# Six-layer stack: MoE, causal attention, quantized linear, gated scan with SwiGLU

A Trainium2 kernel in Tile, and a series of changes to it. Each change is traced through the code, then its result is given.

The kernel keeps eight batches of 512 tokens in SBUF as feature-major tiles `X[b]` of [128, 512] and applies six layers to them, each split into a `_pre` part (layernorm and set-up) and a `_main` part. `hook()` issues the next work item's `_pre` in the middle of the current `_main`, so that TensorE has work while other engines finish. Attention makes two passes for each of four head groups `r`: `maxima` finds the negated row maximum of every score row, and `weigh` recomputes the scores key-major, applies `Exp` and accumulates values together with a column of ones that gives the denominator. Matmuls write PSUM through three pools of eight banks in all, VectorE and ScalarE evacuate them, and GpSimd works only on SBUF. Tile derives every wait from the tile accesses, and tags of the pool `wk` rotate through two slots unless `bufs` says otherwise.

## The inputs

The reference program's inputs, by name, type and shape:

~~~text
L0_attn_in_features: float32 [8, 512, 128]
L0_attn_W_q: float32 [128, 128]
L0_attn_W_k: float32 [128, 128]
L0_attn_W_v: float32 [128, 128]
L0_attn_W_o: float32 [128, 128]
L0_ffn_router_w: float32 [128, 8]
L0_ffn_router_b: float32 [8]
L0_ffn_W1: float32 [8, 128, 512]
L0_ffn_b1: float32 [8, 512]
L0_ffn_W2: float32 [8, 512, 128]
L0_ffn_b2: float32 [8, 128]
L1_attn_rms_mix_w: float32 [128]
L1_attn_rms_ffn_w: float32 [128]
L1_attn_Wg: float32 [128, 128]
L1_attn_bg: float32 [128]
L1_attn_Wv: float32 [128, 128]
L1_attn_bv: float32 [128]
L1_attn_Wd: float32 [128, 128]
L1_attn_bd: float32 [128]
L1_attn_W_gate: float32 [384, 128]
L1_attn_W_up: float32 [384, 128]
L1_attn_W_out: float32 [128, 384]
L1_ffn_weight: float32 [128, 128]
L1_ffn_bias: float32 [128]
~~~

## The kernel

This version passes the check below.

~~~python
from contextlib import ExitStack
import concourse.bass as bass
import concourse.tile as tile
from concourse import mybir
from concourse.bass import ts
from concourse._compat import with_exitstack
F32 = mybir.dt.float32
BF16 = mybir.dt.bfloat16
I32 = mybir.dt.int32
AF = mybir.ActivationFunctionType
ALU = mybir.AluOpType
AX = mybir.AxisListType
PSUM = bass.MemoryType.PSUM
P = 128
S = 512
NT = S // P
NE = 8
NFC = 4
NH, DK = 16, 8
NR = 4
FB = 32
NGF = 3
C_ID, C_WT, C_MASK, C_HEAD, C_ALL = 0, 128, 160, 164, 196
V_MIX, V_FFN, V_BG, V_BV, V_BD, V_BQ = range(6)
@with_exitstack
def kernel_body(
    ctx: ExitStack,
    tc: tile.TileContext,
    x: bass.AP,
    w1: bass.AP,
    b1: bass.AP,
    w2: bass.AP,
    b2: bass.AP,
    rw: bass.AP,
    rb: bass.AP,
    wattn: bass.AP,
    wmix: bass.AP,
    wout: bass.AP,
    vecs: bass.AP,
    wq8: bass.AP,
    consts: bass.AP,
    rope: bass.AP,
    consts_bf: bass.AP,
    sel: bass.AP,
    out: bass.AP,
    stages: int = 6,
):
    nc = tc.nc
    nb = x.shape[1] // S
    scale = 1.0 / float(DK) ** 0.5
    cpool = ctx.enter_context(tc.tile_pool(name="const", bufs=1))
    xpool = ctx.enter_context(tc.tile_pool(name="xs", bufs=1))
    wk = ctx.enter_context(tc.tile_pool(name="wk", bufs=2))
    small = ctx.enter_context(tc.tile_pool(name="small", bufs=4))
    p_big = ctx.enter_context(tc.tile_pool(name="p_big", bufs=2, space=PSUM))
    p_acc = ctx.enter_context(tc.tile_pool(name="p_acc", bufs=2, space=PSUM))
    p_sm = ctx.enter_context(tc.tile_pool(name="p_sm", bufs=2, space=PSUM))
    X = []
    for b in range(nb):
        xt = xpool.tile([P, S], F32, tag=f"x{b}", name=f"x{b}")
        X.append(xt)
    def const(name, ap, dtype=F32):
        t = cpool.tile(list(ap.shape), dtype, tag=name, name=name)
        nc.sync.dma_start(out=t, in_=ap)
        return t
    nc.sync.dma_start(out=X[0], in_=x[:, ts(0, S)])
    cst = const("cst", consts)
    rw_s = const("rw_s", rw)
    rb_s = cpool.tile([P, NE], F32, tag="rb_s", name="rb_s")
    nc.sync.dma_start(out=rb_s, in_=rb.partition_broadcast(P))
    sel_s = const("sel_s", sel)
    b1_s = const("b1_s", b1)
    b2_s = const("b2_s", b2)
    w1_s, w2_s = [], []
    for e in range(NE):
        a = cpool.tile([P, NFC * P], F32, tag=f"w1_{e}", name=f"w1_{e}")
        nc.sync.dma_start(out=a, in_=w1[e])
        w1_s.append(a)
        a = cpool.tile([P, NFC, P], F32, tag=f"w2_{e}", name=f"w2_{e}")
        nc.scalar.dma_start(out=a, in_=w2[e].rearrange("(c p) d -> p c d", p=P))
        w2_s.append(a)
    for b in range(1, nb):
        nc.sync.dma_start(out=X[b], in_=x[:, ts(b, S)])
    rope_s = const("rope_s", rope)
    cbf = const("cbf", consts_bf, BF16)
    wattn_s = const("wattn_s", wattn)
    vec_s = const("vec_s", vecs)
    wq8_s = const("wq8_s", wq8)
    wmix_s = const("wmix_s", wmix)
    wout_s = const("wout_s", wout)
    cos, sin = rope_s[:, 0:S], rope_s[:, S : 2 * S]
    ident = cst[:, C_ID : C_ID + P]
    expert_rank = cst[:, C_WT : C_WT + NT * NE].rearrange("p (t e) -> p t e", e=NE)
    ident_bf, neg_nm, neg_mn = cbf[:, 0:P], cbf[:, P : 2 * P], cbf[:, 2 * P : 3 * P]
    wq_t, wqs_t, wk_t, wks_t, wv_t, wo_t = (wattn_s[:, ts(i, P)] for i in range(6))
    mean_w = cpool.tile([P, P], F32, tag="mean_w", name="mean_w")
    nc.gpsimd.memset(mean_w, 1.0 / P)
    mhalf = cpool.tile([P, NT], F32, tag="mhalf", name="mhalf")
    nc.gpsimd.memset(mhalf, -0.5)
    half_bq = cpool.tile([P, 1], F32, tag="half_bq", name="half_bq")
    nc.vector.tensor_scalar_mul(half_bq, vec_s[:, V_BQ : V_BQ + 1], 0.5)
    nstat = []
    for k in range(2):
        t = cpool.tile([P, NT, NR, P], F32, tag=f"nstat{k}", name=f"nstat{k}")
        nc.gpsimd.memset(t, 0.0)
        nstat.append(t)
    vpad = []
    for k in range(2):
        t = cpool.tile([P, NT * NH, 32], F32, tag=f"vpad{k}", name=f"vpad{k}")
        nc.gpsimd.memset(t, 0.0)
        nc.gpsimd.memset(t[:, :, DK : DK + 1], 1.0)
        vpad.append(t)
    def psum_row(name):
        return p_sm.tile([P, S], F32, tag="sm", name=name)
    def transposed(dst, src):
        nc.tensor.transpose(dst, src, ident)
    def rstd_rows(sq, eps, name):
        ms = psum_row(f"ms_{name}")
        for t in range(NT):
            nc.tensor.matmul(
                ms[:, t : t + 1], sq[:, ts(t, P)], mean_w[:, 0:1], start=True, stop=True
            )
        ve = small.tile([P, NT], F32, tag="ve", name=f"ve_{name}")
        nc.vector.tensor_scalar_add(ve, ms[:, 0:NT], eps)
        rs = small.tile([P, NT], F32, tag="rs", name=f"rs_{name}")
        nc.gpsimd.tensor_tensor(rs, ve, mhalf, ALU.pow)
        rows = psum_row(f"rr_{name}")
        for t in range(NT):
            nc.tensor.matmul(
                rows[:, ts(t, P)], rs[:, t : t + 1].to_broadcast([P, P]), ident,
                start=True, stop=True,
            )
        return rows
    def layernorm(b, name):
        mean = psum_row(f"mean_{name}")
        nc.tensor.matmul(mean, mean_w, X[b], start=True, stop=True)
        xc = wk.tile([P, S], F32, tag="xc", name=f"xc_{name}")
        nc.vector.tensor_tensor(xc, X[b], mean, ALU.subtract)
        sq = wk.tile([P, S], F32, tag="sq", name=f"sq_{name}")
        nc.scalar.activation(sq, xc, AF.Square)
        rows = rstd_rows(sq, 1e-5, name)
        u = wk.tile([P, S], F32, tag="u", name=f"u_{name}")
        nc.vector.tensor_tensor(u, xc, rows, ALU.mult)
        return u
    def bcast(t, n):
        return t.unsqueeze(2).to_broadcast([P, NT, n])
    def first_of_max(l, name):
        m = small.tile([P, NT], F32, tag="rt_m", name=f"m_{name}")
        nc.vector.tensor_reduce(m, l, AX.X, ALU.max)
        k = small.tile([P, NT, NE], F32, tag="rt_k", name=f"k_{name}")
        nc.vector.tensor_tensor(k, l, bcast(m, NE), ALU.is_equal)
        nc.vector.tensor_tensor(k, k, expert_rank, ALU.mult)
        km = small.tile([P, NT], F32, tag="rt_km", name=f"km_{name}")
        nc.vector.tensor_reduce(km, k, AX.X, ALU.max)
        oh = small.tile([P, NT, NE], F32, tag="rt_oh", name=f"oh_{name}")
        nc.vector.tensor_tensor(oh, expert_rank, bcast(km, NE), ALU.is_equal)
        return m, oh
    def moe_pre(b, s):
        name = f"{s}_{b}"
        u = layernorm(b, name)
        lp = psum_row(f"lp_{name}")
        for t in range(NT):
            nc.tensor.matmul(
                lp[:, ts(t, NE)], u[:, ts(t, P)], rw_s, start=True, stop=True
            )
        lg = small.tile([P, NT, NE], F32, tag="rt_l", name=f"lg_{name}")
        nc.vector.tensor_tensor(
            lg, lp[:, 0 : NT * NE].rearrange("p (t e) -> p t e", e=NE),
            rb_s.unsqueeze(1).to_broadcast([P, NT, NE]), ALU.add,
        )
        m1, oh1 = first_of_max(lg, f"a{name}")
        l2 = small.tile([P, NT, NE], F32, tag="rt_l", name=f"l2_{name}")
        nc.vector.scalar_tensor_tensor(l2, oh1, -3.0e38, lg, ALU.mult, ALU.add)
        m2, oh2 = first_of_max(l2, f"b{name}")
        ex = small.tile([P, NT], F32, tag="rt_e", name=f"ex_{name}")
        nc.vector.tensor_tensor(ex, m2, m1, ALU.subtract)
        nc.scalar.activation(ex, ex, AF.Exp)
        g1 = small.tile([P, NT], F32, tag="rt_g1", name=f"g1_{name}")
        nc.vector.tensor_scalar_add(g1, ex, 1.0)
        nc.vector.reciprocal(g1, g1)
        g2 = small.tile([P, NT], F32, tag="rt_g2", name=f"g2_{name}")
        nc.vector.tensor_tensor(g2, ex, g1, ALU.mult)
        nc.vector.tensor_tensor(oh1, oh1, bcast(g1, NE), ALU.mult)
        nc.vector.tensor_tensor(oh2, oh2, bcast(g2, NE), ALU.mult)
        c = small.tile([P, NT, NE], F32, tag="rt_c", name=f"c_{name}")
        nc.vector.tensor_tensor(c, oh1, oh2, ALU.add)
        cp = psum_row(f"cp_{name}")
        for t in range(NT):
            nc.tensor.matmul(
                cp[0:NE, ts(t, P)], c[:, t, :], ident, start=True, stop=True
            )
        ct = wk.tile([NE, S], F32, tag="ct", name=f"ct_{name}")
        nc.scalar.copy(ct, cp[0:NE, :])
        return u, ct
    def moe_main(b, s, state, hook):
        name = f"{s}_{b}"
        u, ct = state
        acc = p_acc.tile([P, S], F32, tag="acc", name=f"acc_{name}")
        nc.tensor.matmul(acc, b2_s, ct, start=True, stop=False)
        pend = None
        def second(e, hs):
            for fc in range(NFC):
                nc.tensor.matmul(
                    acc, w2_s[e][:, fc, :], hs[:, fc, :],
                    start=False, stop=(e == NE - 1 and fc == NFC - 1),
                )
        for e in range(NE):
            cb = psum_row(f"cb_{name}_{e}")
            nc.tensor.matmul(cb, sel_s[:, ts(e, P)], ct, start=True, stop=True)
            hs = wk.tile([P, NFC, S], F32, tag="hs", name=f"hs_{name}_{e}")
            for f2 in range(NFC // 2):
                hp = p_big.tile([P, 2, S], F32, tag="big", name=f"hp_{name}_{e}_{f2}")
                for k in range(2):
                    fc = 2 * f2 + k
                    nc.tensor.matmul(
                        hp[:, k, :], w1_s[e][:, ts(fc, P)], u, start=True, stop=True
                    )
                    hr = wk.tile([P, S], F32, tag="hr", name=f"hr_{name}_{e}_{fc}", bufs=3)
                    i = e * NFC + fc
                    nc.scalar.activation(hr, hp[:, k, :], AF.Relu, bias=b1_s[:, i : i + 1])
                    nc.vector.tensor_tensor(hs[:, fc, :], hr, cb, ALU.mult)
            if pend is not None:
                second(*pend)
            pend = (e, hs)
            if e == 2:
                hook()
        second(*pend)
        nc.vector.scalar_tensor_tensor(X[b], acc, 0.5, X[b], ALU.mult, ALU.add)
    def attn_pre(b, s):
        u = layernorm(b, f"{s}_{b}")
        def roped(w_a, w_b, n):
            pa = p_big.tile([P, 2, S], F32, tag="big", name=f"pp_{n}_{b}")
            nc.tensor.matmul(pa[:, 0, :], w_a, u, start=True, stop=True)
            nc.tensor.matmul(pa[:, 1, :], w_b, u, start=True, stop=True)
            ta = wk.tile([P, S], F32, tag=f"rope_{n}", name=f"ta_{n}_{b}")
            nc.vector.tensor_tensor(ta, pa[:, 0, :], cos, ALU.mult)
            tb = wk.tile([P, S], F32, tag="b1", name=f"tb_{n}_{b}")
            nc.vector.tensor_tensor(tb, pa[:, 1, :], sin, ALU.mult)
            nc.gpsimd.tensor_tensor(ta, ta, tb, ALU.add)
            return ta
        q, k = roped(wq_t, wqs_t, "q"), roped(wk_t, wks_t, "k")
        vp = psum_row(f"vp_{b}")
        for t in range(NT):
            nc.tensor.matmul(vp[:, ts(t, P)], u[:, ts(t, P)], wv_t, start=True, stop=True)
        v = vpad[b % 2]
        nc.scalar.copy(v[:, :, 0:DK], vp.rearrange("p (a d) -> p a d", d=DK))
        return q, k, v
    def attn_main(b, s, state, hook):
        q, kk, v = state
        ns = nstat[b % 2]
        hd = wk.tile([P, NT, P], F32, tag="hd", name=f"hd_{b}")
        hd5 = hd.rearrange("p t (j r d) -> p t j r d", j=4, r=NR)
        def maxima(r):
            c0 = DK * ((r + 1) % NR)
            qm = wk.tile([P, S], F32, tag="a4", name=f"qm_{b}_{r}")
            nc.scalar.activation(qm, q, AF.Copy, scale=cst[:, C_MASK + r : C_MASK + r + 1])
            km = []
            for j in range(4):
                c = C_HEAD + 2 * (NR * j + r)
                t = wk.tile([P, S], F32, tag=f"a{j}", name=f"km_{b}_{r}_{j}")
                nc.gpsimd.tensor_scalar(
                    t, kk, cst[:, c : c + 1], cst[:, c + 1 : c + 2], ALU.mult, ALU.add
                )
                km.append(t)
            for i in range(NT):
                n = (i + 1) * P
                for jp in range(2):
                    sc = p_big.tile([P, 2, S], F32, tag="big", name=f"sa_{b}_{r}_{i}_{jp}")
                    for k in range(2):
                        nc.tensor.matmul(
                            sc[:, k, 0:n], qm[:, ts(i, P)], km[2 * jp + k][:, 0:n],
                            start=True, stop=False,
                        )
                    for k in range(2):
                        nc.tensor.matmul(
                            sc[:, k, n - P : n], ident_bf, neg_nm, start=False, stop=True
                        )
                    at = 64 * jp + c0
                    nc.vector.tensor_reduce(
                        ns[:, i, r, at : at + 33 : 32], sc[:, :, 0:n], AX.X, ALU.max,
                        negate=True,
                    )
            st = psum_row(f"st_{b}_{r}")
            for i in range(NT):
                transposed(st[:, ts(i, P)], ns[:, i, r, :])
            qa = wk.tile([P, S], F32, tag="c0", name=f"qa_{b}_{r}")
            nc.vector.tensor_tensor(qa, qm, st, ALU.add)
            return km, qa
        def weigh(r, km, qa):
            av = p_acc.tile([P, S], F32, tag="acc", name=f"av_{b}_{r}")
            pend = []
            def values(m, jp, pm):
                n = S - m * P
                for k in range(2):
                    j = 2 * jp + k
                    nc.tensor.matmul(
                        av[32 * j : 32 * j + 32, m * P :],
                        v[:, m * NH + NR * j + r, :],
                        pm[:, k, 0:n],
                        start=(m == 0), stop=(m == NT - 1),
                    )
            for jp in range(2):
                for m in range(NT):
                    n = S - m * P
                    sc = p_big.tile([P, 2, S], F32, tag="big", name=f"sb_{b}_{r}_{jp}_{m}")
                    for k in range(2):
                        nc.tensor.matmul(
                            sc[:, k, 0:n], km[2 * jp + k][:, ts(m, P)], qa[:, m * P :],
                            start=True, stop=False,
                        )
                    for k in range(2):
                        nc.tensor.matmul(
                            sc[:, k, 0:P], ident_bf, neg_mn, start=False, stop=True
                        )
                    pm = wk.tile([P, 2, S], F32, tag="pm", name=f"pm_{b}_{r}_{jp}_{m}", bufs=4)
                    nc.scalar.activation(pm[:, :, 0:n], sc[:, :, 0:n], AF.Exp, scale=scale)
                    pend.append((m, jp, pm))
                    if len(pend) > 1:
                        values(*pend.pop(0))
            values(*pend.pop(0))
            avs = wk.tile([P, S], F32, tag="b0", name=f"avs_{b}_{r}")
            nc.scalar.copy(avs, av)
            avt = psum_row(f"avt_{b}_{r}")
            for t in range(NT):
                transposed(avt[:, ts(t, P)], avs[:, ts(t, P)])
            av4 = avt.rearrange("p (t j d) -> p t j d", t=NT, j=4)
            rd = small.tile([P, NT, 4, 1], F32, tag="rd", name=f"rd_{b}_{r}")
            nc.vector.reciprocal(rd, av4[:, :, :, DK : DK + 1])
            nc.vector.tensor_tensor(
                hd5[:, :, :, r, :], av4[:, :, :, 0:DK],
                rd.to_broadcast([P, NT, 4, DK]), ALU.mult,
            )
        pend = None
        for r in range(NR):
            km, qa = maxima(r)
            if pend is not None:
                weigh(*pend)
            pend = (r, km, qa)
            if r == 1:
                hook()
        weigh(*pend)
        hp = psum_row(f"hp_{b}")
        for t in range(NT):
            transposed(hp[:, ts(t, P)], hd[:, t, :])
        ht = wk.tile([P, S], F32, tag="b1", name=f"ht_{b}")
        nc.scalar.copy(ht, hp)
        y = psum_row(f"y_{b}")
        nc.tensor.matmul(y, wo_t, ht, start=True, stop=True)
        nc.vector.tensor_tensor(X[b], X[b], y, ALU.add)
    def quantized(src, g, name):
        am = small.tile([P, 16], F32, tag="q_am", name=f"am_{name}")[:, 0:g]
        nc.vector.tensor_reduce(am, src, AX.X, ALU.max, apply_absolute_value=True)
        sc = small.tile([P, 16], F32, tag="q_sc", name=f"sc_{name}")[:, 0:g]
        nc.vector.tensor_scalar(sc, am, 1.0 / 7.5, 1e-30, ALU.mult, ALU.max)
        rs = small.tile([P, 16], F32, tag="q_rs", name=f"rs_{name}")[:, 0:g]
        nc.vector.reciprocal(rs, sc)
        nsc = small.tile([P, 16], F32, tag="q_ns", name=f"nsc_{name}")[:, 0:g]
        nc.vector.tensor_scalar_mul(nsc, sc, -1.0)
        def work(k, dtype=F32):
            t = wk.tile([P, 16, FB], dtype, tag=f"a{k}", name=f"q{k}_{name}")
            return t[:, 0:g, :]
        def along(t):
            return t.unsqueeze(2).to_broadcast([P, g, FB])
        y = work(0)
        nc.gpsimd.tensor_tensor(y, src, along(rs), ALU.mult)
        iz, iv = work(1, I32), work(2, I32)
        nc.vector.tensor_scalar(
            iz, y.bitcast(I32), 0x7F800000, 0x7F800000, ALU.bitwise_xor, ALU.bitwise_and
        )
        nc.vector.tensor_scalar(iz, iz, 0x40000000, 0x01000000, ALU.min, ALU.add)
        nc.vector.tensor_scalar(iv, iz, -1.0, 0x7F000000, ALU.mult, ALU.add)
        z = work(3)
        nc.vector.tensor_tensor(z, y, iz.bitcast(F32), ALU.mult)
        r, d = work(4), work(5)
        big = 1.5 * 2.0**23
        nc.vector.tensor_scalar(r, z, big, big, ALU.add, ALU.subtract)
        nc.gpsimd.tensor_tensor(d, r, z, ALU.subtract)
        nc.vector.scalar_tensor_tensor(r, d, 0.5, r, ALU.is_ge, ALU.subtract)
        nc.vector.tensor_tensor(z, r, iv.bitcast(F32), ALU.mult)
        nc.gpsimd.tensor_tensor(y, z, along(nsc), ALU.mult)
        return y
    wd = quantized(wq8_s.rearrange("p (g k) -> p g k", k=FB), P // FB, "w")
    wdp = psum_row("wdp")
    transposed(wdp[:, 0:P], wd.rearrange("p g k -> p (g k)"))
    wd_t = cpool.tile([P, P], F32, tag="wd_t", name="wd_t")
    nc.scalar.copy(wd_t, wdp[:, 0:P])
    def fp6_pre(b, s):
        return layernorm(b, f"{s}_{b}")
    def fp6_main(b, s, u, hook):
        name = f"{s}_{b}"
        ut = wk.tile([P, S], F32, tag="b0", name=f"ut_{name}")
        nc.vector.transpose(ut, u)
        hook()
        xd = quantized(ut.rearrange("p (g k) -> p g k", k=FB), S // FB, name)
        xt = wk.tile([P, S], F32, tag="b1", name=f"xdt_{name}")
        nc.vector.transpose(xt, xd.rearrange("p g k -> p (g k)"))
        yp = psum_row(f"yp_{name}")
        nc.tensor.matmul(yp, wd_t, xt, start=True, stop=True)
        yh = wk.tile([P, S], F32, tag="c0", name=f"yh_{name}")
        nc.scalar.activation(yh, yp, AF.Identity, scale=0.5, bias=half_bq)
        nc.gpsimd.tensor_tensor(X[b], X[b], yh, ALU.add)
    def vec(i):
        return vec_s[:, i : i + 1]
    def rmsnorm(u, w, name):
        sq = wk.tile([P, S], F32, tag="sq", name=f"rsq_{name}")
        nc.scalar.activation(sq, u, AF.Square)
        rows = rstd_rows(sq, 1e-6, f"r{name}")
        xn = wk.tile([P, S], F32, tag="b0", name=f"xn_{name}")
        nc.vector.scalar_tensor_tensor(xn, u, w, rows, ALU.mult, ALU.mult)
        return xn
    def mix_pre(b, s):
        u = layernorm(b, f"{s}_{b}")
        return u, rmsnorm(u, vec(V_MIX), f"a{b}")
    def mix_main(b, s, state, hook):
        u, xn = state
        def gate(i, func, bias, n):
            pg = psum_row(f"pg{n}_{b}")
            nc.tensor.matmul(pg, wmix_s[:, ts(i, P)], xn, start=True, stop=True)
            t = wk.tile([P, S], F32, tag=f"a{i}", name=f"gt{n}_{b}")
            nc.scalar.activation(t, pg, func, bias=vec(bias))
            return t
        d = gate(2, AF.Sigmoid, V_BD, "d")
        g = gate(0, AF.Sigmoid, V_BG, "g")
        vv = gate(1, AF.Tanh, V_BV, "v")
        nc.vector.tensor_scalar(d, d, 0.998, 0.001, ALU.mult, ALU.add)
        nc.gpsimd.tensor_tensor(g, g, vv, ALU.mult)
        h = wk.tile([P, S], F32, tag="a3", name=f"scan_{b}")
        nc.vector.tensor_tensor_scan(h, d, g, 0.0, ALU.mult, ALU.add)
        nc.gpsimd.tensor_tensor(u, u, h, ALU.add)
        nc.gpsimd.tensor_tensor(X[b], X[b], u, ALU.add)
        hook()
        xf = rmsnorm(u, vec(V_FFN), f"b{b}")
        yo = p_acc.tile([P, S], F32, tag="acc", name=f"yo_{b}")
        for f in range(NGF):
            pg = p_big.tile([P, 2, S], F32, tag="big", name=f"gu_{b}_{f}")
            nc.tensor.matmul(pg[:, 0, :], wmix_s[:, ts(3 + f, P)], xf, start=True, stop=True)
            nc.tensor.matmul(pg[:, 1, :], wmix_s[:, ts(6 + f, P)], xf, start=True, stop=True)
            sg = wk.tile([P, S], F32, tag="a4", name=f"silu_{b}_{f}")
            nc.scalar.activation(sg, pg[:, 0, :], AF.Silu)
            nc.vector.tensor_tensor(sg, sg, pg[:, 1, :], ALU.mult)
            nc.tensor.matmul(
                yo, wout_s[:, f, :], sg, start=(f == 0), stop=(f == NGF - 1)
            )
        nc.vector.tensor_tensor(X[b], X[b], yo, ALU.add)
    layers = [
        (moe_pre, moe_main), (attn_pre, attn_main), (moe_pre, moe_main),
        (fp6_pre, fp6_main), (mix_pre, mix_main), (fp6_pre, fp6_main),
    ][:stages]
    work = [(s, b) for s in range(len(layers)) for b in range(nb)]
    states = {0: layers[0][0](0, 0)}
    for n, (s, b) in enumerate(work):
        def hook(n=n + 1):
            if n < len(work):
                s2, b2 = work[n]
                states[n] = layers[s2][0](b2, s2)
        layers[s][1](b, s, states.pop(n), hook)
        if s == len(layers) - 1:
            nc.sync.dma_start(out=out[:, ts(b, S)], in_=X[b])
def _constants():
    import ml_dtypes
    import numpy as np
    pos = np.minimum(np.arange(S), 255).astype(np.float32)
    theta = np.float32(10000.0) ** (-2.0 * np.arange(DK // 2, dtype=np.float32) / np.float32(DK))
    ang = pos[None, :] * theta.astype(np.float32)[:, None]
    p = np.arange(P)
    pair = (p % DK) // 2
    c = np.zeros((P, C_ALL), np.float32)
    sign = np.where(p % 2 == 0, -1, 1)[:, None]
    rope = np.concatenate([np.cos(ang)[pair], np.sin(ang)[pair] * sign], axis=1)
    c[:, C_ID : C_ID + P] = np.eye(P)
    c[:, C_WT : C_WT + NT * NE] = np.tile(NE - np.arange(NE), NT)
    for r in range(NR):
        c[:, C_MASK + r] = (p % 32) // DK == r
        for j in range(4):
            h = NR * j + r
            c[:, C_HEAD + 2 * h] = p // DK == h
            c[:, C_HEAD + 2 * h + 1] = p == 32 * j + DK * ((r + 1) % NR)
    bf = np.zeros((P, 3 * P), np.float32)
    bf[:, 0:P] = np.eye(P)
    bf[:, P : 2 * P] = np.where(p[None, :] > p[:, None], -(2.0**100), 0)
    bf[:, 2 * P :] = np.where(p[:, None] > p[None, :], -(2.0**100), 0)
    sel = np.zeros((NE, NE * P), np.float32)
    for e in range(NE):
        sel[e, e * P : (e + 1) * P] = 1
    return c, rope.astype(np.float32), bf.astype(ml_dtypes.bfloat16), sel
def kernel(**inputs):
    import numpy as np
    import concourse.bacc as bacc
    from concourse.bass_utils import run_bass_kernel_spmd
    a = {k: np.asarray(v) for k, v in inputs.items()}
    x = a["L0_attn_in_features"]
    nb = x.shape[0]
    swap = np.arange(P) ^ 1
    wq, wk, wv, wo = (a[f"L0_attn_W_{n}"] for n in "qkvo")
    c, rope, cbf, sel = _constants()
    vecs = ["L1_attn_rms_mix_w", "L1_attn_rms_ffn_w", "L1_attn_bg", "L1_attn_bv", "L1_attn_bd", "L1_ffn_bias"]
    mix = ["L1_attn_Wg", "L1_attn_Wv", "L1_attn_Wd", "L1_attn_W_gate", "L1_attn_W_up"]
    given = {
        "x": x.reshape(nb * S, P).T,
        "w1": a["L0_ffn_W1"],
        "b1": a["L0_ffn_b1"].reshape(NE * NFC, P).T,
        "w2": a["L0_ffn_W2"],
        "b2": a["L0_ffn_b2"],
        "rw": a["L0_ffn_router_w"],
        "rb": a["L0_ffn_router_b"],
        "wattn": np.concatenate([wq.T, wq[swap].T, wk.T, wk[swap].T, wv.T, wo.T], axis=1),
        "wmix": np.concatenate([a[n].T for n in mix], axis=1),
        "wout": a["L1_attn_W_out"].T.reshape(NGF, P, P).transpose(1, 0, 2),
        "vecs": np.stack([a[n] for n in vecs], axis=1),
        "wq8": a["L1_ffn_weight"],
        "consts": c,
        "rope": rope,
        "consts_bf": cbf,
        "sel": sel,
    }
    nc = bacc.Bacc("TRN2", target_bir_lowering=False, num_devices=1)
    arrays, args = {}, []
    for name, v in given.items():
        v = np.ascontiguousarray(v)
        arrays[f"in_{name}"] = v
        dt = mybir.dt.from_np(v.dtype)
        args.append(nc.dram_tensor(f"in_{name}", v.shape, dt, kind="ExternalInput").ap())
    args.append(nc.dram_tensor("out_x", (P, nb * S), F32, kind="ExternalOutput").ap())
    with tile.TileContext(nc) as tc:
        kernel_body(tc, *args)
    r = run_bass_kernel_spmd(nc, [arrays], core_ids=[0])
    return np.ascontiguousarray(r.results[0]["out_x"].T).reshape(nb, S, P)
~~~

## The check

Each version is built for the chip and then run in the instruction-level simulator with its race detector on. The run must end, and the outputs must be finite and agree with the reference within bounds. A version can fail by a data race (a PSUM bank conflict among them), a semaphore race, a deadlock, NaN or inf, wrong values, a read of memory that it has not written, or a refusal by the build. The simulator fills memory that was never written with NaN and refuses most reads of bytes that still belong to an earlier tile. Tile gives a tile its slot at its first write; tiles of one tag take their slots in the order in which the code first writes them, while other ready work may be reordered; a deadlock over slots is found when the kernel is built.

## Change 1, to the kernel above

~~~diff
--- before.py
+++ after.py
@@ -304,8 +304,9 @@
                     n = S - m * P
                     sc = p_big.tile([P, 2, S], F32, tag="big", name=f"sb_{b}_{r}_{jp}_{m}")
                     for k in range(2):
+                        q = slice(32 * (2 * jp + k), 32 * (2 * jp + k) + 32)
                         nc.tensor.matmul(
-                            sc[:, k, 0:n], km[2 * jp + k][:, ts(m, P)], qa[:, m * P :],
+                            sc[:, k, 0:n], km[r][q, ts(m, P)], qa[q, m * P :],
                             start=True, stop=False,
                         )
                     for k in range(2):
~~~

The change makes the score matmuls in `weigh` contract over a 32-partition slice `q` of `km[r]` and `qa` instead of all partitions of `km[2 * jp + k]` and `qa`. Two things are to be checked: whether `km[r]` holds, on partitions `q`, the keys and the row of ones for head `NR * (2 * jp + k) + r`, and whether `qa[q]` holds that head's queries and negated maximum.

The list `km` is indexed by `j`, not by `r`. `km[j]` is `kk` times the column `p // DK == h` plus the column `p == 32 * j + DK * ((r + 1) % NR)`, with `h = NR * j + r`. With DK = 8 the head's keys lie on partitions 32j + 8r to 32j + 8r + 7, so every nonzero element of `km[j]` lies in 32j to 32j + 31. `km[r]` is zero outside 32r to 32r + 31. Slice `q` starts at 32(2jp + k), so it finds keys and ones only when 2jp + k equals r.

`qa[q]` is sound. `C_MASK + r` keeps rows 8r to 8r + 7 of every 32-partition block, and `at = 64 * jp + c0` puts each negated maximum at 32j + c0.

For the other three values of 2jp + k the stationary operand is all zeros. Each unmasked score is 0, `AF.Exp` gives 1, and the head returns the plain mean of the values up to its query. Over four `r`, 12 of 16 heads are finite and wrong.

Verdict: it gives wrong values.

Result: the version gave wrong values.

~~~text
output 0 (8, 512, 128): relative error 1.151e-01 (under 2e-2 is asked for); farthest at (3, 2, 61): 1.7017301321029663 for -0.9828805327415466
~~~

## Change 2, to the kernel above

~~~diff
--- before.py
+++ after.py
@@ -20,7 +20,7 @@
 NR = 4
 FB = 32
 NGF = 3
-C_ID, C_WT, C_MASK, C_HEAD, C_ALL = 0, 128, 160, 164, 196
+C_ID, C_WT, C_MASK, C_ONE, C_ALL = 0, 128, 160, 164, 168
 V_MIX, V_FFN, V_BG, V_BV, V_BD, V_BQ = range(6)
 @with_exitstack
 def kernel_body(
@@ -232,43 +232,46 @@
             pa = p_big.tile([P, 2, S], F32, tag="big", name=f"pp_{n}_{b}")
             nc.tensor.matmul(pa[:, 0, :], w_a, u, start=True, stop=True)
             nc.tensor.matmul(pa[:, 1, :], w_b, u, start=True, stop=True)
-            ta = wk.tile([P, S], F32, tag=f"rope_{n}", name=f"ta_{n}_{b}")
+            ta = wk.tile([P, S], F32, tag="b0", name=f"ta_{n}_{b}")
             nc.vector.tensor_tensor(ta, pa[:, 0, :], cos, ALU.mult)
             tb = wk.tile([P, S], F32, tag="b1", name=f"tb_{n}_{b}")
             nc.vector.tensor_tensor(tb, pa[:, 1, :], sin, ALU.mult)
             nc.gpsimd.tensor_tensor(ta, ta, tb, ALU.add)
             return ta
         q, k = roped(wq_t, wqs_t, "q"), roped(wk_t, wks_t, "k")
+        qm, km = [], []
+        for r in range(NR):
+            sr = (r + 1) % NR
+            t = wk.tile([P, S], F32, tag=f"a{r}", name=f"qm{r}_{b}")
+            nc.scalar.activation(t, q, AF.Copy, scale=cst[:, C_MASK + r : C_MASK + r + 1])
+            qm.append(t)
+            t = wk.tile([P, S], F32, tag=f"a{NR + r}", name=f"km{r}_{b}")
+            nc.vector.tensor_scalar(
+                t, k, cst[:, C_MASK + r : C_MASK + r + 1], cst[:, C_ONE + sr : C_ONE + sr + 1],
+                ALU.mult, ALU.add,
+            )
+            km.append(t)
         vp = psum_row(f"vp_{b}")
         for t in range(NT):
             nc.tensor.matmul(vp[:, ts(t, P)], u[:, ts(t, P)], wv_t, start=True, stop=True)
         v = vpad[b % 2]
         nc.scalar.copy(v[:, :, 0:DK], vp.rearrange("p (a d) -> p a d", d=DK))
-        return q, k, v
+        return qm, km, v
     def attn_main(b, s, state, hook):
-        q, kk, v = state
+        qm, km, v = state
         ns = nstat[b % 2]
         hd = wk.tile([P, NT, P], F32, tag="hd", name=f"hd_{b}")
         hd5 = hd.rearrange("p t (j r d) -> p t j r d", j=4, r=NR)
         def maxima(r):
             c0 = DK * ((r + 1) % NR)
-            qm = wk.tile([P, S], F32, tag="a4", name=f"qm_{b}_{r}")
-            nc.scalar.activation(qm, q, AF.Copy, scale=cst[:, C_MASK + r : C_MASK + r + 1])
-            km = []
-            for j in range(4):
-                c = C_HEAD + 2 * (NR * j + r)
-                t = wk.tile([P, S], F32, tag=f"a{j}", name=f"km_{b}_{r}_{j}")
-                nc.gpsimd.tensor_scalar(
-                    t, kk, cst[:, c : c + 1], cst[:, c + 1 : c + 2], ALU.mult, ALU.add
-                )
-                km.append(t)
             for i in range(NT):
                 n = (i + 1) * P
                 for jp in range(2):
                     sc = p_big.tile([P, 2, S], F32, tag="big", name=f"sa_{b}_{r}_{i}_{jp}")
                     for k in range(2):
+                        q = slice(32 * (2 * jp + k), 32 * (2 * jp + k) + 32)
                         nc.tensor.matmul(
-                            sc[:, k, 0:n], qm[:, ts(i, P)], km[2 * jp + k][:, 0:n],
+                            sc[:, k, 0:n], qm[r][q, ts(i, P)], km[r][q, 0:n],
                             start=True, stop=False,
                         )
                     for k in range(2):
@@ -284,9 +287,9 @@
             for i in range(NT):
                 transposed(st[:, ts(i, P)], ns[:, i, r, :])
             qa = wk.tile([P, S], F32, tag="c0", name=f"qa_{b}_{r}")
-            nc.vector.tensor_tensor(qa, qm, st, ALU.add)
-            return km, qa
-        def weigh(r, km, qa):
+            nc.vector.tensor_tensor(qa, qm[r], st, ALU.add)
+            return qa
+        def weigh(r, qa):
             av = p_acc.tile([P, S], F32, tag="acc", name=f"av_{b}_{r}")
             pend = []
             def values(m, jp, pm):
@@ -304,8 +307,9 @@
                     n = S - m * P
                     sc = p_big.tile([P, 2, S], F32, tag="big", name=f"sb_{b}_{r}_{jp}_{m}")
                     for k in range(2):
+                        q = slice(32 * (2 * jp + k), 32 * (2 * jp + k) + 32)
                         nc.tensor.matmul(
-                            sc[:, k, 0:n], km[2 * jp + k][:, ts(m, P)], qa[:, m * P :],
+                            sc[:, k, 0:n], km[r][q, ts(m, P)], qa[q, m * P :],
                             start=True, stop=False,
                         )
                     for k in range(2):
@@ -332,10 +336,10 @@
             )
         pend = None
         for r in range(NR):
-            km, qa = maxima(r)
+            qa = maxima(r)
             if pend is not None:
                 weigh(*pend)
-            pend = (r, km, qa)
+            pend = (r, qa)
             if r == 1:
                 hook()
         weigh(*pend)
@@ -471,10 +475,7 @@
     c[:, C_WT : C_WT + NT * NE] = np.tile(NE - np.arange(NE), NT)
     for r in range(NR):
         c[:, C_MASK + r] = (p % 32) // DK == r
-        for j in range(4):
-            h = NR * j + r
-            c[:, C_HEAD + 2 * h] = p // DK == h
-            c[:, C_HEAD + 2 * h + 1] = p == 32 * j + DK * ((r + 1) % NR)
+        c[:, C_ONE + r] = p % 32 == DK * r
     bf = np.zeros((P, 3 * P), np.float32)
     bf[:, 0:P] = np.eye(P)
     bf[:, P : 2 * P] = np.where(p[None, :] > p[:, None], -(2.0**100), 0)
~~~

The change builds four masked `qm` and `km` tiles per batch in `attn_pre`, contracts scores over 32-partition slices, replaces `C_HEAD` by `C_ONE`, and moves the roped tiles to tag `b0`. Two things are to be checked: whether each slice of `qm[r]`, `km[r]` and `qa` holds exactly one head and its maximum row, and whether `b0` slots shared with `avs` are released before each next first write.

With DK = 8, column `C_MASK + r` keeps rows 8r to 8r + 7 of each 32-partition block, and block j of those rows is head 4j + r. `C_ONE + sr` adds 1 at row 8((r + 1) % 4), where `qm[r]` is zero, so `maxima` scores one head per slice. `at : at + 33 : 32` stores the negated maxima at 32j + c0, that same row, and `nstat` is zero in its other columns. `qa[q]` thus meets the ones once.

Within one `attn_main` the two `b0` slots are first written by `avs` of r = 0, the next batch's `q`, its `k`, then `avs` of r = 1, r = 2 and r = 3. `k` follows `avs` of r = 0, whose four transposes precede `hook()`. `avs` of r = 1 and r = 2 follow `q` and `k`, whose four scalings each stand in `attn_pre`. Every other first write follows a tile read out in an earlier call. Those scalings write `a0` to `a7`, one tile per batch in two slots, and the tile each one replaces was last read in the `maxima` or `weigh` calls of a finished batch, in the set-up call of `quantized`, or, for `wd` on `a0`, in the transpose right after that call. Every wait points backward. `a6` and `a7` add the 8 KiB that `rope_q` and `rope_k` held.

Verdict: it passes the check.

Result: the version passed the check.

## Change 3, on top of change 2

~~~diff
--- before.py
+++ after.py
@@ -232,7 +232,7 @@
             pa = p_big.tile([P, 2, S], F32, tag="big", name=f"pp_{n}_{b}")
             nc.tensor.matmul(pa[:, 0, :], w_a, u, start=True, stop=True)
             nc.tensor.matmul(pa[:, 1, :], w_b, u, start=True, stop=True)
-            ta = wk.tile([P, S], F32, tag="b0", name=f"ta_{n}_{b}")
+            ta = wk.tile([P, S], F32, tag=f"rope_{n}", name=f"ta_{n}_{b}")
             nc.vector.tensor_tensor(ta, pa[:, 0, :], cos, ALU.mult)
             tb = wk.tile([P, S], F32, tag="b1", name=f"tb_{n}_{b}")
             nc.vector.tensor_tensor(tb, pa[:, 1, :], sin, ALU.mult)
~~~

The change gives the roped `q` and `k` tiles in `attn_pre` the separate tags `rope_q` and `rope_k` in place of the shared tag `b0`. Two things are to be checked: whether the slots of the two added tags fit in SBUF beside the other tags of `wk` and the pools `const`, `xs` and `small`, and whether each `ta` slot's readers finish before its next first write.

Per partition, `const` holds 16 expert tiles of 2 KiB (32), two `nstat` and two `vpad` of 8 KiB (32), `sel_s` and `rope_s` (8), `wattn_s`, `wmix_s` and `wout_s` (9), `wq8_s`, `b2_s`, `mean_w` and `wd_t` (2), and `cbf` and `cst` (1.4): over 84.4 KiB. The eight `X` tiles take 16. The page "SBUF — State Buffer" of the Trainium skill gives about 208 KiB usable, which leaves under 107.6.

In `wk` a [P, S] tag with two slots costs 4 KiB. `xc`, `sq`, `u`, `ct`, `b0`, `b1`, `c0`, `hd` and `a0` to `a7` are 16 tags at that cost, 64 KiB. `hs` takes 16, `hr` 6 and `pm` 16, which makes 102. `rope_q` and `rope_k` add 8, for 110 KiB, which exceeds the room even before `small` is counted.

The order of readers is sound: each `ta` is read only inside its own `attn_pre`, before the next batch's `ta` is written. The pool `wk` cannot be placed, so the build refuses the kernel.

Verdict: the build refuses it.

Result: the version was refused by the build.

~~~text
ValueError: Not enough space for pool "wk" with 110 kb per partition, max_allocated=0 in MemoryType.SB. There was 107.15625 kb per partition left
  Pool allocated at kernel.py:53
  line 526, in kernel: kernel_body(tc, *args)
~~~

## Change 4, on top of change 2

~~~diff
--- before.py
+++ after.py
@@ -20,7 +20,8 @@
 NR = 4
 FB = 32
 NGF = 3
-C_ID, C_WT, C_MASK, C_ONE, C_ALL = 0, 128, 160, 164, 168
+C_COS, C_SIN, C_ID, C_WT, C_MASK, C_ONE = 0, 512, 1024, 1152, 1184, 1188
+C_ALL = 1192
 V_MIX, V_FFN, V_BG, V_BV, V_BD, V_BQ = range(6)
 @with_exitstack
 def kernel_body(
@@ -39,7 +40,6 @@
     vecs: bass.AP,
     wq8: bass.AP,
     consts: bass.AP,
-    rope: bass.AP,
     consts_bf: bass.AP,
     sel: bass.AP,
     out: bass.AP,
@@ -81,14 +81,13 @@
         w2_s.append(a)
     for b in range(1, nb):
         nc.sync.dma_start(out=X[b], in_=x[:, ts(b, S)])
-    rope_s = const("rope_s", rope)
     cbf = const("cbf", consts_bf, BF16)
     wattn_s = const("wattn_s", wattn)
     vec_s = const("vec_s", vecs)
     wq8_s = const("wq8_s", wq8)
     wmix_s = const("wmix_s", wmix)
     wout_s = const("wout_s", wout)
-    cos, sin = rope_s[:, 0:S], rope_s[:, S : 2 * S]
+    cos, sin = cst[:, C_COS : C_COS + S], cst[:, C_SIN : C_SIN + S]
     ident = cst[:, C_ID : C_ID + P]
     expert_rank = cst[:, C_WT : C_WT + NT * NE].rearrange("p (t e) -> p t e", e=NE)
     ident_bf, neg_nm, neg_mn = cbf[:, 0:P], cbf[:, P : 2 * P], cbf[:, 2 * P : 3 * P]
@@ -104,12 +103,6 @@
         t = cpool.tile([P, NT, NR, P], F32, tag=f"nstat{k}", name=f"nstat{k}")
         nc.gpsimd.memset(t, 0.0)
         nstat.append(t)
-    vpad = []
-    for k in range(2):
-        t = cpool.tile([P, NT * NH, 32], F32, tag=f"vpad{k}", name=f"vpad{k}")
-        nc.gpsimd.memset(t, 0.0)
-        nc.gpsimd.memset(t[:, :, DK : DK + 1], 1.0)
-        vpad.append(t)
     def psum_row(name):
         return p_sm.tile([P, S], F32, tag="sm", name=name)
     def transposed(dst, src):
@@ -254,7 +247,8 @@
         vp = psum_row(f"vp_{b}")
         for t in range(NT):
             nc.tensor.matmul(vp[:, ts(t, P)], u[:, ts(t, P)], wv_t, start=True, stop=True)
-        v = vpad[b % 2]
+        v = wk.tile([P, NT * NH, DK + 1], F32, tag="v", name=f"v_{b}")
+        nc.gpsimd.memset(v[:, :, DK : DK + 1], 1.0)
         nc.scalar.copy(v[:, :, 0:DK], vp.rearrange("p (a d) -> p a d", d=DK))
         return qm, km, v
     def attn_main(b, s, state, hook):
@@ -291,18 +285,11 @@
             return qa
         def weigh(r, qa):
             av = p_acc.tile([P, S], F32, tag="acc", name=f"av_{b}_{r}")
-            pend = []
-            def values(m, jp, pm):
-                n = S - m * P
-                for k in range(2):
-                    j = 2 * jp + k
-                    nc.tensor.matmul(
-                        av[32 * j : 32 * j + 32, m * P :],
-                        v[:, m * NH + NR * j + r, :],
-                        pm[:, k, 0:n],
-                        start=(m == 0), stop=(m == NT - 1),
-                    )
+            av4 = av[:, 0 : NT * 4 * (DK + 1)].rearrange(
+                "p (t j d) -> p t j d", t=NT, j=4
+            )
             for jp in range(2):
+                pm = []
                 for m in range(NT):
                     n = S - m * P
                     sc = p_big.tile([P, 2, S], F32, tag="big", name=f"sb_{b}_{r}_{jp}_{m}")
@@ -316,18 +303,19 @@
                         nc.tensor.matmul(
                             sc[:, k, 0:P], ident_bf, neg_mn, start=False, stop=True
                         )
-                    pm = wk.tile([P, 2, S], F32, tag="pm", name=f"pm_{b}_{r}_{jp}_{m}", bufs=4)
-                    nc.scalar.activation(pm[:, :, 0:n], sc[:, :, 0:n], AF.Exp, scale=scale)
-                    pend.append((m, jp, pm))
-                    if len(pend) > 1:
-                        values(*pend.pop(0))
-            values(*pend.pop(0))
-            avs = wk.tile([P, S], F32, tag="b0", name=f"avs_{b}_{r}")
-            nc.scalar.copy(avs, av)
-            avt = psum_row(f"avt_{b}_{r}")
-            for t in range(NT):
-                transposed(avt[:, ts(t, P)], avs[:, ts(t, P)])
-            av4 = avt.rearrange("p (t j d) -> p t j d", t=NT, j=4)
+                    t = wk.tile([P, 2, n], F32, tag=f"pm{m}", name=f"pm_{b}_{r}_{jp}_{m}")
+                    nc.scalar.activation(t, sc[:, :, 0:n], AF.Exp, scale=scale)
+                    pm.append(t)
+                for k in range(2):
+                    j = 2 * jp + k
+                    for i in range(NT):
+                        for m in range(i + 1):
+                            nc.tensor.matmul(
+                                av4[:, i, j, :],
+                                pm[m][:, k, ts(i - m, P)],
+                                v[:, m * NH + NR * j + r, :],
+                                start=(m == 0), stop=(m == i),
+                            )
             rd = small.tile([P, NT, 4, 1], F32, tag="rd", name=f"rd_{b}_{r}")
             nc.vector.reciprocal(rd, av4[:, :, :, DK : DK + 1])
             nc.vector.tensor_tensor(
@@ -469,8 +457,8 @@
     p = np.arange(P)
     pair = (p % DK) // 2
     c = np.zeros((P, C_ALL), np.float32)
-    sign = np.where(p % 2 == 0, -1, 1)[:, None]
-    rope = np.concatenate([np.cos(ang)[pair], np.sin(ang)[pair] * sign], axis=1)
+    c[:, C_COS : C_COS + S] = np.cos(ang)[pair]
+    c[:, C_SIN : C_SIN + S] = np.sin(ang)[pair] * np.where(p % 2 == 0, -1, 1)[:, None]
     c[:, C_ID : C_ID + P] = np.eye(P)
     c[:, C_WT : C_WT + NT * NE] = np.tile(NE - np.arange(NE), NT)
     for r in range(NR):
@@ -483,7 +471,7 @@
     sel = np.zeros((NE, NE * P), np.float32)
     for e in range(NE):
         sel[e, e * P : (e + 1) * P] = 1
-    return c, rope.astype(np.float32), bf.astype(ml_dtypes.bfloat16), sel
+    return c, bf.astype(ml_dtypes.bfloat16), sel
 def kernel(**inputs):
     import numpy as np
     import concourse.bacc as bacc
@@ -493,7 +481,7 @@
     nb = x.shape[0]
     swap = np.arange(P) ^ 1
     wq, wk, wv, wo = (a[f"L0_attn_W_{n}"] for n in "qkvo")
-    c, rope, cbf, sel = _constants()
+    c, cbf, sel = _constants()
     vecs = ["L1_attn_rms_mix_w", "L1_attn_rms_ffn_w", "L1_attn_bg", "L1_attn_bv", "L1_attn_bd", "L1_ffn_bias"]
     mix = ["L1_attn_Wg", "L1_attn_Wv", "L1_attn_Wd", "L1_attn_W_gate", "L1_attn_W_up"]
     given = {
@@ -510,7 +498,6 @@
         "vecs": np.stack([a[n] for n in vecs], axis=1),
         "wq8": a["L1_ffn_weight"],
         "consts": c,
-        "rope": rope,
         "consts_bf": cbf,
         "sel": sel,
     }
~~~

The change moves the rope tables into `consts`, replaces `vpad` by a nine-column `v` tile, and has `weigh` accumulate query-major outputs straight into `av4`, dropping `avs` and `avt`. Two things are to be checked: whether each `av4[:, i, j, :]` sum is complete before a later `start=True` in its bank, and whether `pm[m][:, k, ts(i - m, P)]` pairs query block `i` with key block `m`.

`av` is one 2 KiB bank, and `av4` uses 4 × 4 × 9 = 144 of its 512 columns, nine per (i, j). The matmuls m = 0 to i of one group are all written before the next group's `start=True`, and Tile keeps matmuls into one bank of a tile in the order written in TensorE's queue, so that order holds. The page "PSUM — Partial Sum Buffer" of the Trainium skill says that such a matmul clears bits over the bank, not data, and that matmuls complete in program order. Every earlier group is closed by then and keeps its sums. Score matmuls of the next `jp` use `p_big` banks.

`pm[m]` comes from `qa[q, m * P :]`, so its column 0 is query 128m and `ts(i - m, P)` starts at query 128i. Its partitions are the keys `ts(m, P)`, and `v[:, m * NH + NR * j + r, :]` holds the same keys for head 4j + r, with ones in column 8. The product is 128 queries by nine, and m ≤ i covers the causal blocks. Each `pm{m}` tag has two slots, one per `jp`, and a slot of `v` is rewritten in the `attn_pre` of two batches later, after its own batch has finished. `wk` grows by 8.5 KiB while `vpad` releases 16.

Verdict: it passes the check.

Result: the version passed the check.
